# Two-layer block with expert mixture, cross-attention and butterfly feed-forward network

A Trainium2 kernel in raw Bass, and a series of changes to it. Each change is traced through the code, then its result is given.

The kernel runs a two-layer block over four batch items: shifted rows and a compressed convolution enter the residual stream, a routed expert feed-forward follows, then cross-attention, then a feed-forward whose up and down weights come from butterfly factors. Each engine has its own instruction stream in one block: SP issues DMAs, GPSIMD does powers, masks and row additions, ACT evaluates functions and copies PSUM, DVE normalises, gates and adds to the stream, and PE does matmuls and transposes. Eight PSUM banks are reused throughout by fixed rules such as `GATE_BANKS`, `T_BANK` and `A_BANK`, while many SBUF buffers are doubled by batch parity. The order between engines comes only from named semaphores whose running counts are mostly computed from batch, tile or head indices.

## The inputs

The reference program's inputs, by name, type and shape:

~~~text
x: float32 [4, 512, 128]
ctx_1024: float32 [4, 77, 128]
L0_xattn_conv_w: float32 [4, 128, 128]
L0_xattn_conv_b: float32 [128]
L0_ffn_routing_W: float32 [8, 128]
L0_ffn_expert_bias: float32 [8]
L0_ffn_sW1: float32 [128, 64]
L0_ffn_sb1: float32 [64]
L0_ffn_sW2: float32 [64, 128]
L0_ffn_sb2: float32 [128]
L0_ffn_rW1: float32 [8, 128, 64]
L0_ffn_rb1: float32 [8, 64]
L0_ffn_rW2: float32 [8, 64, 128]
L0_ffn_rb2: float32 [8, 128]
L1_xattn_Wq: float32 [128, 128]
L1_xattn_bq: float32 [128]
L1_xattn_Wk: float32 [128, 128]
L1_xattn_bk: float32 [128]
L1_xattn_Wv: float32 [128, 128]
L1_xattn_bv: float32 [128]
L1_xattn_Wo: float32 [128, 128]
L1_xattn_bo: float32 [128]
L1_ffn_W_exp: float32 [128, 512]
L1_ffn_b_exp: float32 [512]
L1_ffn_up_weights: float32 [9, 256, 2, 2]
L1_ffn_up_bias: float32 [512]
L1_ffn_down_weights: float32 [9, 256, 2, 2]
L1_ffn_W_con: float32 [512, 128]
L1_ffn_b_con: float32 [128]
L1_ffn_down_bias: float32 [128]
~~~

## The kernel

This version passes the check below. Parts that the changes do not touch are left out, as marked.

~~~python
from contextlib import ExitStack
import concourse.bass as bass
from concourse import mybir
F32 = mybir.dt.float32
F32R = mybir.dt.float32r
BF16 = mybir.dt.bfloat16
ALU = mybir.AluOpType
ACT = mybir.ActivationFunctionType
AX = mybir.AxisListType
P = 128
EPS = 1e-5
def two_layer_block(nc, inp, out):
    x, ctx_in = inp["x"], inp["ctx_1024"]
    B, S, D = x.shape
    C = ctx_in.shape[1]
    NT = S // P
    RATE = inp["L0_xattn_conv_w"].shape[0]
    HALF = S // 2
    TC = (C - RATE) // RATE + 1
    E, HE = inp["L0_ffn_rb1"].shape
    NJ = E * HE // P
    HID = inp["L1_ffn_W_exp"].shape[1]
    NH = HID // P
    HEADS = 16
    HD = D // HEADS
    NG = D // 32
    HG = HEADS // NG
    SCALE = float(HD) ** -0.5
    NB = 3
    CUT1 = HALF - TC - P
    CUT3 = S - C - 3 * P
    CW = 96
    ctx = ExitStack()
    with ctx:
        def sb(name, shape, dt=F32):
            return ctx.enter_context(nc.sbuf_tensor(name, shape, dt))
        def sem(name):
            return ctx.enter_context(nc.semaphore(name))
        X = sb("X", [P, B, NT, D])
        XS = sb("XS", [P, B, NT, D])
# ... lines 41 to 107 left out
        KR = sb("KR", [96, NG, B * C], F32R)
        hm = sb("hm", [96, HG])
        ones_p = sb("ones_p", [P, HG, C])
        KS = sb("KS", [P, NG, B, HG, C], F32R)
        VA = sb("VA", [C, B, HEADS, 32])
# ... lines 113 to 115 left out
        QS = sb("QS", [P, 2, NG, S], F32R)
# ... lines 117 to 119 left out
        RING = NJ
        expw = sil[0:C, 0:RING, :]
        US = sb("US", [P, 2, NG, S])
# ... lines 123 to 126 left out
        BW = sb("BW", [P, 3, 12, 2, 2])
        M = sb("M", [P, 2, 3, 8, 8])
# ... lines 129 to 131 left out
        MR = sb("MR", [P, 3, 2, NH, 8])
# ... lines 133 to 138 left out
        U = sb("U", [P, 2, NH, D + 2])
        V = sb("V", [P, 2, NH, D])
        wuh = sb("wuh", [P, HID], F32R)
        wul = mT[:, 0, :]
        nh, nl = qh, ql
        bup = sb("bup", [P, NH])
        bank = [ctx.enter_context(nc.psum_tensor(f"bank{i}", [P, S], F32)) for i in range(8)]
        bw_dram = nc.dram_tensor("bw_dram", (2, 4, 24, 32), F32, kind="Internal").ap()
        mid_dram = nc.dram_tensor("mid_dram", (8, P, 8), F32, kind="Internal").ap()
        mh_dram = nc.dram_tensor("mh_dram", (3, 2, HID, 8), F32, kind="Internal").ap()
        names = """ld_xc ld_conv ld_rows ld_w1 ld_w2 ld_bc ld_cx ld_wa ld_wk ld_wv ld_wexp ld_wcon bw_sorted ld_bw
        rows_z ident_ready consts_ready masks_ready cols_ps cols_ready pool_step dve_step act_step
        conv_ve conv_rstd conv_nrm conv_tp conv_T conv_ps s0_ve s0_ready xs_ready x1_done
        ve_ready rstd_ready ln_nrm tp_ps nT_ready logits_ps lg_ready compared ln_ready sp_ready
        beats_ready rank_ready a_ready cnat_z comb_ready combT_ps cT_ready combT_ready hid_ps silu_done gate_ps gated y_ps x2_done
        cxT_ps cxT_ready k_ps kf_ready k_split KR_ready KS_ready KS_ones v_ps VA_z VA_ready
        q_ps qf_ready q_split a_ps max_done mx_z mx_ready mT_ps mT_ready
        s_ps exp_done pv_done us_ready ut_ps an_ready anT_ps aT_ready o_ps bo_added x3_done
        ones_ready M_ready mid_stored M_sorted MR_ready G_ready wexpT_ps bf_ps bf_ready wup_ps wuh_ready wul_ready nl_ready bup_ready
        hid1_ps hid1_kept gelu_done y1_ps bfin_sum bfin_added x4_done stored""".split()
        s = {n: sem(n) for n in names}
        ld_x = [sem("ld_x_first"), sem("ld_x_rest")]
        ld_xs = [sem("ld_xs_first"), sem("ld_xs_rest")]
        ld_Q = [[sem(f"ld_Q{u}{q}") for q in range(NG)] for u in range(2)]
        ld_M = [sem(f"ld_M{u}") for u in range(2)]
        block = ctx.enter_context(nc.Block())
        R_RB1, R_SB1, R_BQ, R_BK, R_BE, R_UB, R_RW = 0, 4, 5, 6, 7, 11, 15
        NR = R_RW + E
        A_SLOTS = (1, 1, 2, 2, 3, 3, 4, 4, 5, 6, 6, 7, 7, 8, 9, 9)
        MT_SLOT = 10
        UT_SLOTS = (5, 6, 8, 9)
        EXP_SLOTS = (11, 12, 13, 14)
        GATE_BANKS = (4, 5, 2, 3)
        def T_SLOT(b):
            return 4 if b < 0 else 1
        def Q_SLOT(b):
            return 6 if b < 0 else 3
        def BF_SLOTS(b):
            return (1, 3, 12) if b < 0 else (11, 13, 15)
        def T_BANK(k):
            return 0 if k < 2 * B else 2 if k < 2 * B + 2 else 4 + k % 2
        def A_BANK(k):
            return 2 + k % (4 if k < NT * NG else 2)
        def BF_BANK(k, part):
            return ((6, 7, 6) if k == 0 else (2, 3, 2))[part]
        @block.sync
        def _(sp_):
            dma = sp_.dma_start
            def load_shifted(b0, b1):
                bs = slice(b0, b1)
                for t in range(2):
                    dma(XS[:, bs, t, :], x[bs, TC + P * t:TC + P * t + P, :].rearrange("b p d -> p b d")).then_inc(ld_xs[b0 > 0], 16)
                dma(XS[:, bs, 2, :], x[bs, HALF + C:HALF + C + P, :].rearrange("b p d -> p b d")).then_inc(ld_xs[b0 > 0], 16)
                dma(XS[0:CUT3, bs, 3, :], x[bs, HALF + C + P:S, :].rearrange("b p d -> p b d")).then_inc(ld_xs[b0 > 0], 16)
                dma(XS[CUT3:P, bs, 3, :], ctx_in[bs, :, :].rearrange("b p d -> p b d")).then_inc(ld_xs[b0 > 0], 16)
            def load_stream(b0, b1):
                dma(X[:, b0:b1, :, :].rearrange("p b t d -> p (b t) d"),
                    x[b0:b1].rearrange("b (t p) d -> p (b t) d", p=P)).then_inc(ld_x[b0 > 0], 16)
            def row(name):
                return inp[name].rearrange("(a d) -> a d", a=1)
            for b in range(B):
                dma(xc[TC * b:TC * b + TC, :, :],
                    x[b, HALF:HALF + TC * RATE, :].rearrange("(j r) d -> j r d", r=RATE)).then_inc(s["ld_xc"], 16)
            load_shifted(0, 1)
            load_stream(0, 1)
# ... lines 204 to 206 left out
            dma(cx[:, :, :], ctx_in.rearrange("b c d -> c b d")).then_inc(s["ld_cx"], 16)
            sp_.wait_ge(s["rows_z"], 1)
            for r, src in ((R_RW, inp["L0_ffn_routing_W"]), (R_RB1, inp["L0_ffn_rb1"].rearrange("(j e) h -> j (e h)", j=NJ)),
                           (R_BQ, row("L1_xattn_bq")), (R_BK, row("L1_xattn_bk")),
# ... lines 211 to 214 left out
            dma(ebias[:, :], row("L0_ffn_expert_bias").broadcast_to((P, E))).then_inc(s["ld_rows"], 16)
            dma(w1[:, 0:E * HE].rearrange("p (e h) -> p e h", e=E), inp["L0_ffn_rW1"].rearrange("e d h -> d e h")).then_inc(s["ld_w1"], 16)
            dma(w1[:, E * HE:], inp["L0_ffn_sW1"]).then_inc(s["ld_w1"], 16)
            dma(wk[:, :], inp["L1_xattn_Wk"]).then_inc(s["ld_wk"], 16)
            load_stream(1, B)
            dma(wv[:, :], inp["L1_xattn_Wv"]).then_inc(s["ld_wv"], 16)
# ... lines 221 to 225 left out
            W = [inp["L1_ffn_up_weights"], inp["L1_ffn_down_weights"]]
# ... lines 227 to 231 left out
            for u in range(2):
# ... lines 233 to 235 left out
                dma(BW[g64, 2, :, :, :].rearrange("g n r c -> g n (r c)"),
                    W[u][6:9].rearrange("m (k g) r c -> g (m k) (r c)", k=4)).then_inc(s["ld_bw"], 16)
            sp_.wait_ge(s["bw_sorted"], 32)
            for u in range(2):
                dma(BW[64 * u:64 * u + 64, 1, :, :, :].rearrange("g n r c -> g n (r c)"),
# ... lines 241 to 243 left out
            for t, n in ((bob, "L1_xattn_bo"), (bfin, "L1_ffn_b_con"), (bfin2, "L1_ffn_down_bias")):
                dma(t[:, :], row(n).broadcast_to((P, D))).then_inc(s["ld_bc"], 16)
            sp_.wait_ge(s["k_split"], 1)
            for gq in range(NG):
                r = slice(32 * gq, 32 * gq + 32)
                for at, src in ((0, kh), (32, kl), (64, kh)):
                    dma(KR[at:at + 32, gq, :].bitcast(F32), src[r, :].bitcast(F32)).then_inc(s["KR_ready"], 16)
            sp_.wait_ge(s["M_ready"], 1)
            dma(mid_dram.rearrange("i p j -> p i j"), Mo[:, 1, :, :]).then_inc(s["mid_stored"], 16)
            dma(mh_dram[0].rearrange("u (g i) j -> (u g) (i j)", i=8),
                Mo[:, 0, :, :].rearrange("p i j -> p (i j)")).then_inc(s["M_sorted"], 16)
            for u in range(2):
                dma(mh_dram[2, u].rearrange("(i g) j -> g i j", i=8), Mo[64 * u:64 * u + 64, 2, :, :]).then_inc(s["M_sorted"], 16)
            sp_.wait_ge(s["mid_stored"], 16)
            dma(mh_dram[1].rearrange("u (a i c) j -> (u a) i (c j)", a=8, i=8),
                mid_dram.rearrange("i (n c) j -> n i (c j)", c=8)).then_inc(s["M_sorted"], 16)
            sp_.wait_ge(s["M_sorted"], 16 * 4)
            for d in range(3):
                dma(MR[:, d, :, :, :].rearrange("p u t j -> p (u t) j"),
                    mh_dram[d].rearrange("u (t p) j -> p (u t) j", p=P)).then_inc(s["MR_ready"], 16)
            def stack_q(b, gq):
                u = b % 2
                sp_.wait_ge(s["q_split"], b + 1)
                if b >= 2:
                    sp_.wait_ge(s["exp_done"], HEADS * (b - 2) + HG * (gq + 1))
                r = slice(32 * gq, 32 * gq + 32)
                for at, src in ((0, qh), (32, qh), (64, ql)):
                    dma(QS[at:at + 32, u, gq, :].bitcast(F32), src[r, u, :].bitcast(F32)).then_inc(ld_Q[u][gq], 16)
            def stack_max(b):
                u = b % 2
                sp_.wait_ge(s["mT_ready"], b + 1)
                if b >= 2:
                    sp_.wait_ge(s["exp_done"], HEADS * (b - 1))
                for gq in range(NG):
                    dma(QS[96:128, u, gq, :].bitcast(F32), mT[32 * gq:32 * gq + 32, u, :].bitcast(F32)).then_inc(ld_M[u], 16)
# ... lines 279 to 281 left out
                if 0 <= b < B - 2:
                    stack_q(b + 2, 0)
                    stack_q(b + 2, 1)
                if b + 1 < B:
                    stack_max(b + 1)
                if b + 2 < B:
                    for gq in range(2 if b >= 0 else 0, NG):
                        stack_q(b + 2, gq)
            for b in range(B):
                sp_.wait_ge(s["x4_done"], b + 1)
                dma(out[b].rearrange("(t p) d -> p t d", p=P), X[:, b, :, :]).then_inc(s["stored"], 16)
            sp_.wait_ge(s["stored"], 16 * B)
        @block.gpsimd
        def _(pool):
            gp = nc.gpsimd
            n = [0]
            def step(ins):
                n[0] += 1
                ins.then_inc(s["pool_step"], 1)
                pool.wait_ge(s["pool_step"], n[0])
            gp.memset(rows[:, :], 0.0).then_inc(s["rows_z"], 1)
# ... lines 303 to 319 left out
            def shift_scales(b):
                pool.wait_ge(s["s0_ve"], b + 1)
                gp.tensor_tensor(smean[:, b, :], smv[:, b, :, 0], nkeep[:, :], ALU.mult)
                step(gp.tensor_tensor(srs[:, b, :], sve[:, b, :], mhalf[:, :], ALU.pow))
                gp.tensor_tensor(sbias[:, b, :], smean[:, b, :], srs[:, b, :], ALU.mult)
                step(gp.tensor_tensor(sscale[:, b, :], srs[:, b, :], keep[:, :], ALU.mult))
                gp.tensor_tensor(sscale[:, b, :], sscale[:, b, :], raw[:, :], ALU.add).then_inc(s["s0_ready"], 1)
            def rstd_of(k):
                pool.wait_ge(s["ve_ready"], k + 1)
                gp.tensor_tensor(rstd[:, k % 2, :], ve[:, k % 2, :], mhalf[:, :], ALU.pow).then_inc(s["rstd_ready"], 1)
            def count_beaten(b):
                pool.wait_ge(s["compared"], b + 1)
                step(gp.tensor_tensor(ties[:, :, :, :].rearrange("p t e f -> p t (e f)"),
                                      ties[:, :, :, :].rearrange("p t e f -> p t (e f)"),
                                      tri[:, :, :].rearrange("p e f -> p (e f)").unsqueeze(1).broadcast_to((P, NT, E * E)), ALU.mult))
                gp.tensor_tensor(beats[:, :, :, :].rearrange("p t e f -> p (t e f)"),
                                 beats[:, :, :, :].rearrange("p t e f -> p (t e f)"),
                                 ties[:, :, :, :].rearrange("p t e f -> p (t e f)"), ALU.add).then_inc(s["beats_ready"], 1)
            def roots_of(b):
                pool.wait_ge(s["sp_ready"], b + 1)
                gp.tensor_tensor(roots[:, :, :], top[:, :, 0:2], phalf[:, :, :], ALU.pow).then_inc(s["a_ready"], 1)
            pool.wait_ge(s["conv_ve"], 1)
            gp.tensor_tensor(crs[:, :], cve[:, :], mhalf[0:B * TC, :], ALU.pow).then_inc(s["conv_rstd"], 1)
            shift_scales(0)
            step(gp.memset(tri[:, :, :], 1.0))
# ... lines 345 to 389 left out
            def blocks_out():
                step(gp.tensor_copy(Mo[0:64, :, :, :].rearrange("p d i j -> p (d i j)"), M[0:64, 1, :, :, :].rearrange("p d i j -> p (d i j)")))
                for d in range(3):
                    last = gp.tensor_copy(Mo[64:128, d, :, :], M[64:128, 1, d, :, :].rearrange("p i j -> p j i"))
                last.then_inc(s["M_ready"], 1)
                pool.wait_ge(s["M_ready"], 1)
            def head_keys(gqs):
                pool.wait_ge(s["KR_ready"], 16 * 3 * NG)
                pool.wait_ge(s["masks_ready"], 1)
                for gq in gqs:
                    for b in range(B):
                        gp.tensor_tensor(KS[0:96, gq, b, :, :],
                                         KR[:, gq, C * b:C * b + C].bitcast(F32).unsqueeze(1).broadcast_to((96, HG, C)),
                                         hm[:, :].unsqueeze(2).broadcast_to((96, HG, C)), ALU.mult).then_inc(s["KS_ready"], 1)
# ... lines 404 to 419 left out
            def add_row(b, k, row_, done):
                pool.wait_ge(s["ln_nrm"], k)
                gp.tensor_tensor(X[:, b, :, :], X[:, b, :, :], row_[:, :].unsqueeze(1).broadcast_to((P, NT, D)),
                                 ALU.add).then_inc(s[done], 1)
# ... lines 424 to 449 left out
            add_row(1, B + 2, bob, "bo_added")
            gp.tensor_tensor(bfin[:, :], bfin[:, :], bfin2[:, :], ALU.add).then_inc(s["bfin_sum"], 1)
            for b in range(2, B):
                rstd_of(B + b)
# ... lines 454 to 459 left out
        def _(act_):
            sc = nc.scalar
            n = [0]
            def step(ins):
                n[0] += 1
                ins.then_inc(s["act_step"], 1)
                act_.wait_ge(s["act_step"], n[0])
            def copy_nT(k):
                act_.wait_ge(s["tp_ps"], k + 1)
                to = nT if k < 2 * B else nh
                sc.copy(to[:, k % 2, :], bank[T_BANK(k)][:, :]).then_inc(s["nT_ready"], 1)
            def copy_q(b):
                act_.wait_ge(s["q_ps"], b + 1)
                if b >= 1:
                    act_.wait_ge(s["q_split"], b)
                sc.activation(qf[:, :], bank[min(b, 1)][:, :], ACT.Identity, bias=cols[:, R_BQ:R_BQ + 1]).then_inc(s["qf_ready"], 1)
            def shift_rows(b):
                act_.wait_ge(s["s0_ready"], b + 1)
                for t in range(NT):
                    last = sc.activation(XS[:, b, t, :], XS[:, b, t, :], ACT.Identity, scale=sscale[:, b, t:t + 1], bias=sbias[:, b, t:t + 1])
                last.then_inc(s["xs_ready"], 1)
            sc.preload_act_table_set("natural_log_exp_and_others")
            act_.wait_ge(s["conv_tp"], 1)
            act_.wait_ge(s["consts_ready"], 1)
            sc.copy(cpad[:, :, :, CUT1:P].rearrange("p b r j -> p r b j"),
                    bank[5][:, 0:RATE * B * TC].rearrange("p (r b j) -> p r b j", r=RATE, b=B)).then_inc(s["conv_T"], 1)
            shift_rows(0)
            act_.wait_ge(s["cxT_ps"], 1)
            sc.copy(cxT[:, :], bank[5][:, 0:B * C]).then_inc(s["cxT_ready"], 1)
            shift_rows(1)
            act_.wait_ge(s["cols_ps"], 1)
            sc.copy(cols[:, 0:NR], bank[7][:, 0:NR]).then_inc(s["cols_ready"], 1)
            copy_nT(0)
            for b in range(B):
                if b:
                    sc.preload_act_table_set("natural_log_exp_and_others")
                act_.wait_ge(s["lg_ready"], b + 1)
                step(sc.activation(el[:, :, :], nlg[:, :, :], ACT.Exp))
                sc.activation(rt[:, :, :], el[:, :, :], ACT.Ln, bias=1.0).then_inc(s["ln_ready"], 1)
                for j in range(NJ + 1):
                    if b == 0 and j == NJ:
                        act_.wait_ge(s["k_ps"], 1)
                        sc.activation(kf[:, :], bank[7][:, 0:B * C], ACT.Identity, bias=cols[:, R_BK:R_BK + 1]).then_inc(s["kf_ready"], 1)
                    if b and j == NJ:
                        copy_nT(b + 1)
                    act_.wait_ge(s["hid_ps"], (NJ + 1) * b + j + 1)
                    hb = bank[2 + ((NJ + 1) * b + j) % 2]
                    if j < NJ:
                        if b >= 1:
                            act_.wait_ge(s["gated"], NJ * (2 * b - 1) + j + 1)
                        sc.activation(sil[:, j, :], hb[:, :], ACT.Silu,
                                      bias=cols[:, R_RB1 + j:R_RB1 + j + 1]).then_inc(s["silu_done"], 1)
                    else:
                        if b >= 2:
                            act_.wait_ge(s["y_ps"], b - 1)
                        sc.activation(g[0:HE, b % 2, NJ, :], hb[0:HE, :], ACT.Silu,
                                      bias=cols[0:HE, R_SB1:R_SB1 + 1]).then_inc(s["silu_done"], 1)
                act_.wait_ge(s["combT_ps"], b + 1)
                sc.copy(cT24[:, :], bank[6][0:NB * E, 0:S // 2].bitcast(BF16)).then_inc(s["cT_ready"], 1)
                sc.copy(g[HE:HE + E + 1, b % 2, NJ, :], bank[1][HE:HE + E + 1, :]).then_inc(s["combT_ready"], 1)
                if b == 0:
                    copy_nT(b + 1)
                if b + 2 < B:
                    shift_rows(b + 2)
                if b >= 2:
                    if b == B - 1:
                        copy_q(0)
                    act_.wait_ge(s["ones_ready"], 1)
                    for gq in (2 * b - 4, 2 * b - 3):
                        last = sc.copy(KS[96:128, gq, :, :, :].rearrange("p b i c -> p b (i c)"),
                                       ones_p[96:128, :, :].rearrange("p i c -> p (i c)").unsqueeze(1).broadcast_to((32, B, HG * C)))
                    last.then_inc(s["KS_ones"], 1)
            act_.wait_ge(s["wexpT_ps"], 1)
            sc.copy(U[:, 0, :, 0:D], bank[7][:, :].rearrange("p (t d) -> p t d", t=NH))
            sc.copy(U[:, 0, :, D:D + 2], cols[:, R_BE:R_BE + NH].unsqueeze(2).broadcast_to((P, NH, 2))).then_inc(s["bf_ready"], 1)
            def copy_butterfly(c):
                k, part = divmod(c, 3)
                act_.wait_ge(s["bf_ps"], c + 1)
                if part < 2:
                    sc.copy(U[:, (k + 1) % 2, 2 * part:2 * part + 2, :],
                            bank[BF_BANK(k, part)][:, 0:2 * (D + 2)].rearrange("p (t d) -> p t d", t=2)).then_inc(s["bf_ready"], 1)
                else:
                    sc.copy(V[:, (k + 1) % 2, :, :], bank[BF_BANK(k, part)][:, :].rearrange("p (t d) -> p t d", t=NH)).then_inc(s["bf_ready"], 1)
            def weights_of(h):
                act_.wait_ge(s["s_ps"], h + 1)
                if h >= RING:
                    act_.wait_ge(s["pv_done"], h - RING + 1)
                sc.activation(expw[:, h % RING, :], bank[4 + h % 2][0:C, :], ACT.Exp, scale=SCALE).then_inc(s["exp_done"], 1)
            def copy_values(q):
                act_.wait_ge(s["pv_done"], HG * (q + 1))
                if q >= 2 * NG:
                    act_.wait_ge(s["ut_ps"], NT * (q // NG - 1))
                sc.copy(US[:, q // NG % 2, q % NG, :], bank[6 + q % 2][:, :]).then_inc(s["us_ready"], 1)
            for b in range(-1, B):
                for i in range(HEADS):
# ... lines 555 to 563 left out
                    if i == MT_SLOT and b + 1 < B:
                        act_.wait_ge(s["mT_ps"], b + 2)
                        if b >= 1:
                            act_.wait_ge(ld_M[(b + 1) % 2], 16 * NG * ((b + 1) // 2))
                        sc.copy(mT[:, (b + 1) % 2, :], bank[0][:, :]).then_inc(s["mT_ready"], 1)
                    if b <= 1 and i in BF_SLOTS(b):
                        copy_butterfly(3 * (b + 1) + BF_SLOTS(b).index(i))
                    if b == 2 and i == MT_SLOT + 1:
                        act_.wait_ge(s["wup_ps"], 1)
                        sc.copy(wuh[:, :], bank[2][:, :]).then_inc(s["wuh_ready"], 1)
                    if i == 8 and b == B - 1:
                        copy_nT(2 * B)
                    if i == 15 and b >= 1:
                        act_.wait_ge(s["anT_ps"], b)
                        sc.copy(aT[:, (b - 1) % 2, :], bank[0][:, :]).then_inc(s["aT_ready"], 1)
            copy_values(NG * B - 1)
            def gelu(k):
                b, j = divmod(k, NH)
                if b:
                    act_.wait_ge(s["hid1_ps"], k + 1)
                else:
                    act_.wait_ge(s["hid1_kept"], k + 1)
                if k == 0:
                    act_.wait_ge(s["bup_ready"], 1)
                if b >= 2:
                    act_.wait_ge(s["y1_ps"], b - 1)
                src = bank[2 + k % 2] if b else g[:, 0, j, :]
                sc.activation(g[:, b % 2, j, :], src[:, :], ACT.Gelu, bias=bup[:, j:j + 1]).then_inc(s["gelu_done"], 1)
            copy_nT(2 * B + 1)
            for j in range(NH):
                gelu(j)
            act_.wait_ge(s["anT_ps"], B)
            sc.copy(aT[:, (B - 1) % 2, :], bank[0][:, :]).then_inc(s["aT_ready"], 1)
            for b in range(1, B):
                for j in range(NH):
# ... lines 599 to 602 left out
        def _(dve):
            v = nc.vector
            n = [0]
            def step(ins):
                n[0] += 1
                ins.then_inc(s["dve_step"], 1)
                dve.wait_ge(s["dve_step"], n[0])
            def moments(src, st, mv_, ve_, ready):
                for t in range(NT):
                    last = v.bn_stats(st[:, t, :], src(t))
                step(last)
                for t in range(NT):
                    last = v.bn_aggr(mv_[:, t, :], st[:, t, :])
                step(last)
                v.tensor_scalar(ve_, mv_[:, :, 1], EPS, None, ALU.add).then_inc(s[ready], 1)
            def shift_moments(b):
                dve.wait_ge(ld_xs[b > 0], 80)
                moments(lambda t: XS[:, b, t, :], stat[:, :, :], smv[:, b, :, :], sve[:, b, :], "s0_ve")
            def shift_add(b):
                dve.wait_ge(s["xs_ready"], b + 1)
                dve.wait_ge(ld_x[b > 0], 16)
                step(v.tensor_tensor(X[:, b, :, :], X[:, b, :, :], XS[:, b, :, :], ALU.add))
                if b == 0:
                    dve.wait_ge(s["conv_ps"], 1)
                    v.tensor_tensor(X[:, 0, 1, :], X[:, 0, 1, :], bank[4][:, 0:D], ALU.add).then_inc(s["x1_done"], 1)
                else:
                    v.tensor_tensor(X[:, b, 1, :], X[:, b, 1, :], comp[:, b, :], ALU.add).then_inc(s["x1_done"], 1)
                dve.wait_ge(s["x1_done"], b + 1)
            def stream_moments(b, k):
                moments(lambda t: X[:, b, t, :], stat[:, :, :], mv[:, k % 2, :, :], ve[:, k % 2, :], "ve_ready")
            def scale_rows(b, k):
                u = k % 2
                dve.wait_ge(s["rstd_ready"], k + 1)
                if k >= 2:
                    dve.wait_ge(s["tp_ps"], k - 1)
                for t in range(NT):
                    last = v.tensor_scalar(nrm[:, u, t, :], X[:, b, t, :], mv[:, u, t, 0:1], rstd[:, u, t:t + 1], ALU.subtract, ALU.mult)
                last.then_inc(s["ln_nrm"], 1)
            def normalise(b, k):
                stream_moments(b, k)
                scale_rows(b, k)
# ... lines 644 to 669 left out
            def ranks(b):
                dve.wait_ge(s["beats_ready"], b + 1)
                v.tensor_reduce(rank[:, :, :], beats[:, :, :, :], axis=AX.X, op=ALU.add).then_inc(s["rank_ready"], 1)
# ... lines 673 to 689 left out
            def split_q(b):
                u = b % 2
                dve.wait_ge(s["qf_ready"], b + 1)
                if b >= 2:
                    for gq in range(NG):
                        dve.wait_ge(ld_Q[u][gq], 48 * (b // 2))
                step(v.tensor_copy(qh[:, u, :], qf[:, :]))
                v.tensor_tensor(ql[:, u, :], qf[:, :], qh[:, u, :].bitcast(F32), ALU.subtract).then_inc(s["q_split"], 1)
            def gate(b, half):
                for j in range(NJ):
                    if half == 0:
                        dve.wait_ge(s["gate_ps"], NJ * b + j + 1)
                        dve.wait_ge(s["silu_done"], (NJ + 1) * b + j + 1)
                        if b >= 2:
                            dve.wait_ge(s["y_ps"], b - 1)
                    c = slice(HALF * half, HALF * half + HALF)
                    v.tensor_tensor(g[:, b % 2, j, c], sil[:, j, c], bank[GATE_BANKS[j]][:, c], ALU.mult).then_inc(s["gated"], 1)
            def add_to_stream(b, src, done):
                v.tensor_tensor(X[:, b, :, :].rearrange("p t d -> p (t d)"), X[:, b, :, :].rearrange("p t d -> p (t d)"),
                                src[:, :], ALU.add).then_inc(s[done], 1)
            def add_y(b):
                dve.wait_ge(s["y_ps"], b + 1)
                add_to_stream(b, bank[6], "x2_done")
# ... lines 713 to 734 left out
            for b in range(B):
# ... lines 736 to 762 left out
                if b == 0:
                    dve.wait_ge(s["kf_ready"], 1)
                    step(v.tensor_copy(kh[:, :], kf[:, :]))
                    v.tensor_tensor(kl[:, :], kf[:, :], kh[:, :].bitcast(F32), ALU.subtract).then_inc(s["k_split"], 1)
            def maximum(b, k):
                gq, t = divmod(k, NT)
                k = NT * NG * b + k
                dve.wait_ge(s["a_ps"], k + 1)
                v.tensor_reduce(nm[:, t, HG * gq:HG * gq + HG], bank[A_BANK(k)][:, 0:HG * C].rearrange("p (i c) -> p i c", i=HG),
                                axis=AX.X, op=ALU.max, negate=True).then_inc(s["max_done"], 1)
            def split_max(b):
                dve.wait_ge(s["max_done"], NT * NG * (b + 1))
# ... lines 775 to 781 left out
            def divide(b, t):
                dve.wait_ge(s["ut_ps"], NT * b + t + 1)
                if b >= 1:
                    dve.wait_ge(s["anT_ps"], b)
                pt = bank[t % 2][:, :].rearrange("p (h c) -> p h c", c=32)
                step(v.reciprocal(rec[:, t % 2, :], pt[:, :, HD]))
                v.tensor_tensor(an[:, t, :].rearrange("p (h d) -> p h d", d=HD), pt[:, :, 0:HD],
                                rec[:, t % 2, :].unsqueeze(2).broadcast_to((P, HEADS, HD)), ALU.mult).then_inc(s["an_ready"], 1)
            def add_o(b):
                dve.wait_ge(s["o_ps"], b + 1)
                dve.wait_ge(s["bo_added"], b + 1)
                add_to_stream(b, bank[1], "x3_done")
            def low_terms(k):
                dve.wait_ge(s["nT_ready"], k + 1)
                v.tensor_tensor(nl[:, k % 2, :], bank[T_BANK(k)][:, :], nh[:, k % 2, :].bitcast(F32), ALU.subtract).then_inc(s["nl_ready"], 1)
            def keep_hidden(j):
                dve.wait_ge(s["hid1_ps"], j + 1)
                v.tensor_copy(g[:, 0, j, :], bank[2 + j % 2][:, :]).then_inc(s["hid1_kept"], 1)
# ... lines 800 to 802 left out
            for b in range(-1, B):
# ... lines 804 to 816 left out
                    if i in UT_SLOTS and b >= 1:
                        divide(b - 1, UT_SLOTS.index(i))
                if b + 1 < B:
                    split_max(b + 1)
                if b == B - 1:
                    low_terms(2 * B)
                    dve.wait_ge(s["x3_done"], 2)
                    stream_moments(1, 2 * B + 1)
                    keep_hidden(0)
                    scale_rows(1, 2 * B + 1)
                    for j in range(1, NH):
                        keep_hidden(j)
                    low_terms(2 * B + 1)
                if b == -1:
                    split_q(b + 2)
                if b == 2:
                    dve.wait_ge(s["wuh_ready"], 1)
                    v.tensor_tensor(wul, bank[2][:, :], wuh[:, :].bitcast(F32), ALU.subtract).then_inc(s["wul_ready"], 1)
                    dve.wait_ge(s["bf_ready"], 1 + 8)
                    v.tensor_tensor(bup[:, :], U[:, 1, :, D], cols[:, R_UB:R_UB + NH], ALU.add).then_inc(s["bup_ready"], 1)
                if b + 3 < B:
                    dve.wait_ge(s["x2_done"], b + 4)
# ... lines 839 to 843 left out
            normalise(B - 2, 3 * B - 2)
            add_o(B - 1)
            dve.wait_ge(s["x3_done"], B)
            stream_moments(B - 1, 3 * B - 1)
            low_terms(2 * B + 2)
            scale_rows(B - 1, 3 * B - 1)
            for b in range(B):
                if b == 1:
                    low_terms(3 * B - 1)
                dve.wait_ge(s["y1_ps"], b + 1)
                dve.wait_ge(s["bfin_added"], b + 1)
                add_to_stream(b, bank[6 + b % 2], "x4_done")
        @block.tensor
        def _(pe):
            mm, tp = nc.tensor.matmul, nc.tensor.transpose
            def compress(b):
                cb = bank[6 if b else 4]
                for r in range(RATE):
                    mm(cb[:, P * b:P * b + P], cpad[:, b, r, :], convw[:, r, :], start=(r == 0), stop=False)
                mm(cb[:, P * b:P * b + P], convm[:, :], convb[:, :], start=False, stop=True).then_inc(s["conv_ps"], 1)
            pe.wait_ge(s["ident_ready"], 1)
            pe.wait_ge(s["conv_nrm"], 1)
            for r in range(RATE):
                last = tp(bank[5][:, r * B * TC:(r + 1) * B * TC], xcn[:, r, :], ident[0:B * TC, 0:B * TC])
            last.then_inc(s["conv_tp"], 1)
            pe.wait_ge(s["ld_conv"], 32)
            pe.wait_ge(s["conv_T"], 1)
            compress(0)
            pe.wait_ge(s["ld_cx"], 16)
# ... lines 873 to 879 left out
            def transposed_rows(k):
                pe.wait_ge(s["ln_nrm"], k + 1)
                for t in range(NT):
                    last = tp(bank[T_BANK(k)][:, P * t:P * t + P], nrm[:, k % 2, t, :], ident[:, :])
                last.then_inc(s["tp_ps"], 1)
            def route(b):
                pe.wait_ge(s["nT_ready"], b + 1)
                if b == 0:
                    pe.wait_ge(s["cols_ready"], 1)
                for t in range(NT):
                    last = mm(bank[0][:, E * t:E * t + E], nT[:, b % 2, P * t:P * t + P], cols[:, R_RW:R_RW + E], start=True, stop=True)
                last.then_inc(s["logits_ps"], 1)
            def query(b):
                pe.wait_ge(s["nT_ready"], B + b + 1)
                if b == 0:
                    pe.wait_ge(s["ld_wa"], 32)
                mm(bank[min(b, 1)][:, :], wq[:, :], nT[:, (B + b) % 2, :], start=True, stop=True).then_inc(s["q_ps"], 1)
            transposed_rows(0)
            compress(3)
            route(0)
            for b in range(B):
                u = b % 2
                if b == 0:
                    pe.wait_ge(s["ld_w1"], 32)
                for j in range(NJ + 1):
                    if b == 0 and j == 2:
                        pe.wait_ge(s["ld_wk"], 16)
                        pe.wait_ge(s["cxT_ready"], 1)
                        mm(bank[7][:, 0:B * C], wk[:, :], cxT[:, :], start=True, stop=True).then_inc(s["k_ps"], 1)
                    if b == 0 and j == NJ:
                        pe.wait_ge(s["ld_wv"], 32)
                        for b_ in range(B):
                            last = mm(bank[5][0:C, D * b_:D * b_ + D], cxT[:, C * b_:C * b_ + C], wv[:, :], start=True, stop=True)
                        last.then_inc(s["v_ps"], 1)
                    if b and j == NJ:
                        pe.wait_ge(s["compared"], b + 1)
                        transposed_rows(b + 1)
                    k = (NJ + 1) * b + j
                    m = P if j < NJ else HE
                    if j >= 2:
                        pe.wait_ge(s["silu_done"], k - 1)
                    mm(bank[2 + k % 2][0:m, :], w1[:, P * j:P * j + m], nT[:, u, :], start=True, stop=True).then_inc(s["hid_ps"], 1)
                pe.wait_ge(s["comb_ready"], b + 1)
                if b == 0:
                    pe.wait_ge(s["masks_ready"], 1)
                    pe.wait_ge(s["x1_done"], 2)
                else:
                    pe.wait_ge(s["x2_done"], b)
                for t in range(NT):
                    tp(bank[1][0:CW, P * t:P * t + P], cnat[:, t, :], ident[:, :])
                    last = tp(bank[6][0:NB * E, P // 2 * t:P // 2 * t + P // 2].bitcast(BF16), c24[:, t, :, :].rearrange("p s e -> p (s e)"), identb[:, :])
                last.then_inc(s["combT_ps"], 1)
                if 1 <= b < B - 1:
                    route(b + 1)
                elif b:
                    query(0)
                pe.wait_ge(s["cT_ready"], b + 1)
                if b == 0:
                    pe.wait_ge(s["VA_ready"], 1)
                for j in range(NJ):
                    if j >= 2:
                        pe.wait_ge(s["silu_done"], (NJ + 1) * (b + 1))
                    mm(bank[GATE_BANKS[j]][:, :], sel[:, 2 * j:2 * j + 2, :].rearrange("p e h -> p (e h)"), cT24[:, :],
                       start=True, stop=True).then_inc(s["gate_ps"], 1)
                if b == 1:
                    pe.wait_ge(s["ld_wexp"], 16)
                    pe.wait_ge(s["kf_ready"], 1)
                    for t in range(NH):
                        last = tp(bank[7][:, P * t:P * t + P], wexp[:, P * t:P * t + P], ident[:, :])
                    last.then_inc(s["wexpT_ps"], 1)
                if b == 0:
# ... lines 951 to 986 left out
            def score(b, k):
# ... lines 988 to 1000 left out
                mm(bank[A_BANK(k)][:, 0:HG * C], QS[0:96, u, gq, P * t:P * t + P],
                   KS[0:96, gq, b, :, :].rearrange("p i c -> p (i c)"), start=True, stop=True).then_inc(s["a_ps"], 1)
            def shifted_score(h):
                b, i = divmod(h, HEADS)
# ... lines 1005 to 1013 left out
            def weighted(h):
                b, i = divmod(h, HEADS)
                q, at = h // HG, 32 * (h % HG)
                pe.wait_ge(s["exp_done"], h + 1)
                if q >= 2:
                    pe.wait_ge(s["us_ready"], q - 1)
                mm(bank[6 + q % 2][at:at + 32, :], VA[:, b, i, :], expw[:, h % RING, :], start=True, stop=True).then_inc(s["pv_done"], 1)
# ... lines 1021 to 1031 left out
            def attended(b):
                pe.wait_ge(s["an_ready"], NT * (b + 1))
                if b + 2 < B:
                    pe.wait_ge(s["mT_ready"], b + 3)
                for t in range(NT):
                    last = tp(bank[0][:, P * t:P * t + P], an[:, t, :], ident[:, :])
                last.then_inc(s["anT_ps"], 1)
            def project(b):
                pe.wait_ge(s["aT_ready"], b + 1)
                for t in range(NT):
                    last = mm(bank[1][:, P * t:P * t + P], aT[:, b % 2, P * t:P * t + P], wo[:, :], start=True, stop=True)
                last.then_inc(s["o_ps"], 1)
            def maxima_by_rows(b):
                pe.wait_ge(s["mx_ready"], b + 1)
                if b >= 2:
                    pe.wait_ge(s["an_ready"], NT * (b - 2) + 3)
                for t in range(NT):
                    last = tp(bank[0][:, P * t:P * t + P], mx[:, t, :, :].bitcast(F32).rearrange("p q c -> p (q c)"), ident[:, :])
                last.then_inc(s["mT_ps"], 1)
            def expand(k):
                b, j = divmod(k, NH)
                pe.wait_ge(s["nT_ready"], 2 * B + b + 1)
                pe.wait_ge(s["nl_ready"], b + 1)
                if 2 <= k < NH + 2:
                    pe.wait_ge(s["hid1_kept"], k - 1)
                elif k >= 2:
                    pe.wait_ge(s["gelu_done"], k - 1)
                o, w = bank[2 + k % 2][:, :], slice(P * j, P * j + P)
                mm(o, wuh[:, w], nh[:, b % 2, :], start=True, stop=False)
                mm(o, wul[:, w], nh[:, b % 2, :], start=False, stop=False)
                mm(o, wuh[:, w], nl[:, b % 2, :], start=False, stop=True).then_inc(s["hid1_ps"], 1)
            for b in range(-1, B):
                for i in range(HEADS):
# ... lines 1065 to 1111 left out
            rows_of_values(B - 1, 3)
            expand(NH + 1)
            attended(B - 1)
            for b in range(B):
                if 1 <= b < B - 1:
                    for j in range(NH):
                        expand(NH * (b + 1) + j)
                    if b + 2 < B:
                        transposed_rows(2 * B + b + 2)
                if b >= 2:
                    pe.wait_ge(s["x4_done"], b - 1)
                for t in range(NT):
                    for j in range(NH):
                        if t == 0:
                            pe.wait_ge(s["gelu_done"], NH * b + j + 1)
                        last = mm(bank[6 + b % 2][:, P * t:P * t + P], g[:, b % 2, j, P * t:P * t + P], V[:, 1, j, :], start=(j == 0), stop=(j == NH - 1))
                    if b == 0 and t == 1:
                        project(B - 1)
                        expand(NH + 2)
                        transposed_rows(2 * B + 2)
                        expand(NH + 3)
                last.then_inc(s["y1_ps"], 1)
def kernel(**inputs):
    import numpy as np
    import concourse.bacc as bacc
    from concourse.bass_utils import run_bass_kernel_spmd
    nc = bacc.Bacc("TRN2", target_bir_lowering=False, num_devices=1)
    arrays, aps = {}, {}
    for name, a in inputs.items():
        a = np.ascontiguousarray(a)
        arrays[f"in_{name}"] = a
        aps[name] = nc.dram_tensor(f"in_{name}", a.shape, mybir.dt.from_np(a.dtype), kind="ExternalInput").ap()
    shape = arrays["in_x"].shape
    out = nc.dram_tensor("out_x", shape, F32, kind="ExternalOutput").ap()
    two_layer_block(nc, aps, out)
    r = run_bass_kernel_spmd(nc, [arrays], core_ids=[0])
    return r.results[0]["out_x"]
~~~

## The check

Each version is built for the chip and then run in the instruction-level simulator with its race detector on. The run must end, and the outputs must be finite and agree with the reference within bounds. A version can fail by a data race (a PSUM bank conflict among them), a semaphore race, a deadlock, NaN or inf, wrong values, a read of memory that it has not written, or a refusal by the build. The simulator fills memory that was never written with NaN and refuses most reads of bytes that still belong to an earlier tile.

## Change 1, to the kernel above

This one passes the check and is taken as given; a later change starts from it.

~~~diff
--- before.py
+++ after.py
@@ -168,6 +168,7 @@
         MT_SLOT = 10
         UT_SLOTS = (5, 6, 8, 9)
         EXP_SLOTS = (11, 12, 13, 14)
+        HID_BANKS = (2, 3, 4, 2, 3), (2, 3, 4, 5, 2)
         GATE_BANKS = (4, 5, 2, 3)
         def T_SLOT(b):
             return 4 if b < 0 else 1
@@ -503,7 +504,7 @@
                     if b and j == NJ:
                         copy_nT(b + 1)
                     act_.wait_ge(s["hid_ps"], (NJ + 1) * b + j + 1)
-                    hb = bank[2 + ((NJ + 1) * b + j) % 2]
+                    hb = bank[HID_BANKS[b > 0][j]]
                     if j < NJ:
                         if b >= 1:
                             act_.wait_ge(s["gated"], NJ * (2 * b - 1) + j + 1)
@@ -916,9 +917,10 @@
                         transposed_rows(b + 1)
                     k = (NJ + 1) * b + j
                     m = P if j < NJ else HE
-                    if j >= 2:
-                        pe.wait_ge(s["silu_done"], k - 1)
-                    mm(bank[2 + k % 2][0:m, :], w1[:, P * j:P * j + m], nT[:, u, :], start=True, stop=True).then_inc(s["hid_ps"], 1)
+                    banks = HID_BANKS[b > 0]
+                    if banks[j] in banks[:j]:
+                        pe.wait_ge(s["silu_done"], (NJ + 1) * b + banks.index(banks[j]) + 1)
+                    mm(bank[banks[j]][0:m, :], w1[:, P * j:P * j + m], nT[:, u, :], start=True, stop=True).then_inc(s["hid_ps"], 1)
                 pe.wait_ge(s["comb_ready"], b + 1)
                 if b == 0:
                     pe.wait_ge(s["masks_ready"], 1)
@@ -936,9 +938,8 @@
                 pe.wait_ge(s["cT_ready"], b + 1)
                 if b == 0:
                     pe.wait_ge(s["VA_ready"], 1)
+                pe.wait_ge(s["silu_done"], (NJ + 1) * (b + 1))
                 for j in range(NJ):
-                    if j >= 2:
-                        pe.wait_ge(s["silu_done"], (NJ + 1) * (b + 1))
                     mm(bank[GATE_BANKS[j]][:, :], sel[:, 2 * j:2 * j + 2, :].rearrange("p e h -> p (e h)"), cT24[:, :],
                        start=True, stop=True).then_inc(s["gate_ps"], 1)
                 if b == 1:
~~~

## Change 2, on top of change 1

~~~diff
--- before.py
+++ after.py
@@ -168,7 +168,7 @@
         MT_SLOT = 10
         UT_SLOTS = (5, 6, 8, 9)
         EXP_SLOTS = (11, 12, 13, 14)
-        HID_BANKS = (2, 3, 4, 2, 3), (2, 3, 4, 5, 2)
+        HID_BANKS = (2, 3, 4, 2, 3), (2, 3, 2, 3, 2)
         GATE_BANKS = (4, 5, 2, 3)
         def T_SLOT(b):
             return 4 if b < 0 else 1
~~~

The change makes the hidden matmuls of every batch after the first alternate between banks 2 and 3, leaving the code that computes their waits as it was. Two things are to be checked: whether bank 3 at `j == 3` is written only after the Silu of `j == 1` has read it, and whether bank 2 at `j == NJ` is written only after the Silu of `j == 2` has read it.

For `b > 0` the list is now `(2, 3, 2, 3, 2)`, and Silu raises `silu_done` five times a batch. At `j == 3` the bank is 3 and `banks.index(banks[j])` is 1, so PE waits for `5 * b + 2`. That is the count of the Silu of `j == 1`, bank 3's only earlier user in the batch, so the first place holds.

At `j == NJ` the bank is 2, used earlier by `j == 0` and by `j == 2`. `index` returns the first position, 0, so PE waits for `5 * b + 1`. In batch 1 that is 6, already met, since `j == 3` waited for 7. The Silu of `j == 2` brings the count to 8.

Between them PE waits on `compared` and `ln_nrm`, which do not count Silus. Silu counts reach DVE in `gate`, behind a `gate_ps` raised only after this matmul. ACT can thus still be reading bank 2 while PE writes `HE` partitions of it. The PSUM page of the Trainium skill makes this a collision.

Verdict: it fails with a data race.

Result: the version failed with a data race.

~~~text
PsumBankConflict: PSUM bank conflict (core 0): Activation READ(bank2) and the earlier PE WRITE(bank2) both use PSUM bank 2, partitions 0-31, and nothing orders them: the earlier instruction is PE instruction #96 and engine Activation is only synchronized with PE instructions through #90. Two engines may not access one 2048-byte PSUM bank within the same 32-partition quadrant at the same time, reads included and whether or not their bytes overlap (here partitions 0-63 on PE and 0-127 on Activation): the bank is one single-ported RAM per partition and the hardware does not arbitrate. On trn2 the NEFF runs to completion and NRT reports TRAINIUM_NC_ERROR_TYPE_PSUM_COLLISION (NRT_EXEC_COMPLETED_WITH_ERR, code 1004), a colliding read can return corrupted data and a colliding Activation or DVE write is mostly dropped; measured for every pairing of a PE write, an Activation read or write and a DVE read or write in one block, clean across quadrants and across banks. Order the two with a semaphore wait, or put them on different banks. (neuron-cc's scheduler fences such pairs, in a pass concourse does not run; Tile serializes the accesses to each PSUM bank.)
[cut]
~~~

## Change 3, to the kernel above

~~~diff
--- before.py
+++ after.py
@@ -288,9 +288,10 @@
                     for gq in range(2 if b >= 0 else 0, NG):
                         stack_q(b + 2, gq)
             for b in range(B):
-                sp_.wait_ge(s["x4_done"], b + 1)
-                dma(out[b].rearrange("(t p) d -> p t d", p=P), X[:, b, :, :]).then_inc(s["stored"], 16)
-            sp_.wait_ge(s["stored"], 16 * B)
+                for h, ts in enumerate((slice(0, NT // 2), slice(NT // 2, NT))):
+                    sp_.wait_ge(s["x4_done"], 2 * b + h + 1)
+                    dma(out[b].rearrange("(t p) d -> p t d", p=P)[:, ts, :], X[:, b, ts, :]).then_inc(s["stored"], 16)
+            sp_.wait_ge(s["stored"], 16 * 2 * B)
         @block.gpsimd
         def _(pool):
             gp = nc.gpsimd
@@ -586,7 +587,7 @@
                 if k == 0:
                     act_.wait_ge(s["bup_ready"], 1)
                 if b >= 2:
-                    act_.wait_ge(s["y1_ps"], b - 1)
+                    act_.wait_ge(s["y1_ps"], 2 * (b - 1))
                 src = bank[2 + k % 2] if b else g[:, 0, j, :]
                 sc.activation(g[:, b % 2, j, :], src[:, :], ACT.Gelu, bias=bup[:, j:j + 1]).then_inc(s["gelu_done"], 1)
             copy_nT(2 * B + 1)
@@ -823,8 +824,9 @@
                     dve.wait_ge(s["x3_done"], 2)
                     stream_moments(1, 2 * B + 1)
                     keep_hidden(0)
+                    keep_hidden(1)
                     scale_rows(1, 2 * B + 1)
-                    for j in range(1, NH):
+                    for j in range(2, NH):
                         keep_hidden(j)
                     low_terms(2 * B + 1)
                 if b == -1:
@@ -850,9 +852,11 @@
             for b in range(B):
                 if b == 1:
                     low_terms(3 * B - 1)
-                dve.wait_ge(s["y1_ps"], b + 1)
                 dve.wait_ge(s["bfin_added"], b + 1)
-                add_to_stream(b, bank[6 + b % 2], "x4_done")
+                for h, ts in enumerate((slice(0, NT // 2), slice(NT // 2, NT))):
+                    dve.wait_ge(s["y1_ps"], 2 * b + h + 1)
+                    v.tensor_tensor(X[:, b, ts, :], X[:, b, ts, :],
+                                    bank[6 + h][:, 0:HALF // P * D].rearrange("p (t d) -> p t d", d=D), ALU.add).then_inc(s["x4_done"], 1)
         @block.tensor
         def _(pe):
             mm, tp = nc.tensor.matmul, nc.tensor.transpose
@@ -1118,19 +1122,21 @@
                         expand(NH * (b + 1) + j)
                     if b + 2 < B:
                         transposed_rows(2 * B + b + 2)
-                if b >= 2:
-                    pe.wait_ge(s["x4_done"], b - 1)
-                for t in range(NT):
+                for t in range(NT):
+                    h, i = divmod(t, NT // 2)
+                    if b and i == 0:
+                        pe.wait_ge(s["x4_done"], 2 * (b - 1) + h + 1)
                     for j in range(NH):
                         if t == 0:
                             pe.wait_ge(s["gelu_done"], NH * b + j + 1)
-                        last = mm(bank[6 + b % 2][:, P * t:P * t + P], g[:, b % 2, j, P * t:P * t + P], V[:, 1, j, :], start=(j == 0), stop=(j == NH - 1))
+                        last = mm(bank[6 + h][:, P * i:P * i + P], g[:, b % 2, j, P * t:P * t + P], V[:, 1, j, :], start=(j == 0), stop=(j == NH - 1))
+                    if i == NT // 2 - 1:
+                        last.then_inc(s["y1_ps"], 1)
                     if b == 0 and t == 1:
                         project(B - 1)
                         expand(NH + 2)
                         transposed_rows(2 * B + 2)
                         expand(NH + 3)
-                last.then_inc(s["y1_ps"], 1)
 def kernel(**inputs):
     import numpy as np
     import concourse.bacc as bacc
~~~

The change computes, adds and stores each batch's final output in two halves through banks 6 and 7, doubles the `y1_ps` and `x4_done` counts, and moves `keep_hidden(1)` ahead of `scale_rows`. Two things are to be checked: whether `bank[6 + h]` has been read by its previous user before a half overwrites it, and whether `keep_hidden(1)` can finish before `ln_nrm` is raised for `2 * B + 1`.

In batch 0 the first half writes bank 6 and the second bank 7. Both were last filled by `weighted` and emptied on ACT by `copy_values`, whose final call, `copy_values(NG * B - 1)`, stands before `gelu(j)`. The Trainium skill's PSUM page calls ScalarE's queue strict FIFO, and PE's first final matmul waits for `gelu_done` at 1. In later batches PE waits for `x4_done` at `2 * (b - 1) + h + 1`, the count DVE raises once it has read `bank[6 + h]` for half `h` of batch `b - 1`. Each bank is empty when rewritten.

`keep_hidden(1)` needs `hid1_ps` at 2, so `expand(0)` and `expand(1)`. `T_BANK(2 * B + 1)` is bank 2, which `expand(2)` fills too. DVE reads it in `keep_hidden(2)` before `low_terms(2 * B + 1)`, in the passing kernel and here. Bank 2 therefore takes `expand(2)` before the transposes, so `transposed_rows(2 * B + 1)`, PE's waiter on that `ln_nrm`, stands behind `expand(1)`. `expand(1)` needs `nl_ready` at 1, from `low_terms(2 * B)`, which DVE has passed. No circle forms.

Verdict: it passes the check.

Result: the version passed the check.

## Change 4, on top of change 3

~~~diff
--- before.py
+++ after.py
@@ -587,7 +587,7 @@
                 if k == 0:
                     act_.wait_ge(s["bup_ready"], 1)
                 if b >= 2:
-                    act_.wait_ge(s["y1_ps"], 2 * (b - 1))
+                    act_.wait_ge(s["y1_ps"], b - 1)
                 src = bank[2 + k % 2] if b else g[:, 0, j, :]
                 sc.activation(g[:, b % 2, j, :], src[:, :], ACT.Gelu, bias=bup[:, j:j + 1]).then_inc(s["gelu_done"], 1)
             copy_nT(2 * B + 1)
~~~

The change makes `gelu` wait, from batch 2 on, for `y1_ps` to reach `b - 1` instead of `2 * (b - 1)`. Two things are to be checked: whether both halves of batch `b - 2` have finished reading `g[:, b % 2, j, :]` when Gelu writes it, and whether the `hid1_ps` count awaited there is raised only behind those reads in the tensor engine's order.

`y1_ps` rises twice a batch in the version it starts from. With the new wait, `gelu` of batch 2 passes at 1, the first half of batch 0, and `gelu` of batch 3 passes at 2, both halves of batch 0 and none of batch 1. This count alone leaves reads of `g[:, b % 2, j, :]` uncovered, so the protection has to come from the wait above it.

That wait is `hid1_ps` at `k + 1`, with `k` equal to `NH * b + j`: at least 9 for batch 2 and 13 for batch 3. Each `expand` raises the count once, so `expand(0)` to `expand(7)` give eight, and the ninth needs `expand(8)`. The line `expand(NH * (b + 1) + j)` issues `expand(8)` to `expand(11)` in iteration 1 of the final loop, behind every final matmul of batch 0. It issues `expand(12)` to `expand(15)` in iteration 2, behind those of batch 1.

The Trainium skill's TensorE page states that matmuls start and complete in program order. Both halves have therefore read `g` when Gelu writes it, and the smaller `y1_ps` wait holds nothing up.

Verdict: it passes the check.

Result: the version passed the check.
